# A change to a kernel

A Trainium2 kernel in Tile. Each change is traced through the code before it is run; then its result is given, and at the end why.

## The kernel

This version passes the check below.

~~~python
import math
from collections import deque
from contextlib import ExitStack
import concourse.bass as bass
import concourse.tile as tile
from concourse import mybir
from concourse.masks import make_identity
from concourse._compat import with_exitstack
F32 = mybir.dt.float32
F32R = mybir.dt.float32r
I32 = mybir.dt.int32
AF = mybir.ActivationFunctionType
ALU = mybir.AluOpType
AX = mybir.AxisListType
PSUM = bass.MemoryType.PSUM
DRAM = bass.MemoryType.DRAM
P = 128
EPS = 1e-6
N_HEADS = 16
NB = 512
def raw(ap):
    return ap.bitcast(F32)
class InOrder:
    def __init__(self, tc, engine):
        self.tc, self.engine, self.before = tc, engine, None
    def __getattr__(self, name):
        call = getattr(self.engine, name)
        def ordered(*args, **kwargs):
            made = call(*args, **kwargs)
            ins = getattr(made, "ins", made)
            if self.before is not None:
                self.tc.add_manual_dep(
                    ins,
                    self.before,
                    mybir.DependencyInfo(mybir.DependencyClass.NoSync, mybir.DependencyReason.DATA),
                    reason="order",
                )
            self.before = ins.name
            return made
        return ordered
class Filler:
    def __init__(self):
        self.items, self.pieces, self.loaded = deque(), deque(), False
    def add(self, item):
        self.items.append(item)
    def left(self):
        return len(self.pieces) + sum(len(pieces) for _, pieces in self.items)
    def step(self):
        if not self.pieces:
            if not self.items:
                return
            load, pieces = self.items.popleft()
            if not self.loaded:
                load()
            self.pieces.extend(pieces)
            self.loaded = bool(self.items)
            if self.items:
                self.items[0][0]()
        self.pieces.popleft()()
@with_exitstack
def tile_cond_transformer_block(
    ctx: ExitStack,
    tc: tile.TileContext,
    x: bass.AP,
    cond_t: bass.AP,
    mod_w: bass.AP,
    mod_b: bass.AP,
    qk_w: bass.AP,
    vo_w: bass.AP,
    ffn_w: bass.AP,
    out: bass.AP,
):
    nc = tc.nc
    pe = InOrder(tc, nc.tensor)
    dve = InOrder(tc, nc.vector)
    act = InOrder(tc, nc.scalar)
    B, L, D = x.shape
    NF = ffn_w.shape[0]
    C = D // P
    DH = D // N_HEADS
    HG = P // DH
    T = L // P
    NH = L // NB
    TB = NB // P
    NT = B * T
    NBLK = NT // TB
    SCALE = 1.0 / math.sqrt(DH)
    KROWS = 3 * DH
    const = ctx.enter_context(tc.tile_pool(name="const", bufs=1))
    dram = ctx.enter_context(tc.tile_pool(name="dram", bufs=1, space=DRAM))
    keep = ctx.enter_context(tc.tile_pool(name="keep", bufs=2))
    ps = ctx.enter_context(tc.tile_pool(name="ps", bufs=2, space=PSUM))
    ident = const.tile([P, P], F32, tag="ident", name="ident")
    make_identity(nc, ident)
    ones = const.tile([P, DH], F32, tag="ones", name="ones")
    dve.memset(ones, 1.0)
    ssq1 = const.tile([P, NT], F32, tag="ssq1", name="ssq1")
    inv1 = const.tile([P, NT], F32, tag="inv1", name="inv1")
    def dram_tile(shape, name: str):
        return dram.tile(shape, F32, tag=name, name=name)
    x1_d = [dram_tile([P, D], f"x1d{t}") for t in range(NT)]
    ffn_d = [dram_tile([P, 2, 3 * D], f"ffnd{f}") for f in range(NF)]
    mod_d = [dram_tile([B, 2, D], f"modd{n}") for n in range(2)]
    def x_rows(ap: bass.AP, t: int):
        return ap[t // T, (t % T) * P : (t % T + 1) * P, :]
    urgent, lazy, count = [], [], {}
    def later(call, tiles, slow: bool = False):
        (lazy if slow else urgent).append((call, {id(t): t for t in tiles}))
    def run(queue, w):
        queue.remove(w)
        w[0]()
    def fresh(pool, shape, dtype, tag: str, name: str, bufs: int):
        tiles = count.setdefault(tag, [])
        if len(tiles) >= bufs:
            for queue in (urgent, lazy):
                for w in [w for w in queue if id(tiles[-bufs]) in w[1]]:
                    run(queue, w)
        tiles.append(pool.tile(shape, dtype, tag=tag, name=name, bufs=bufs))
        return tiles[-1]
    def bank(name: str, shape=(P, NB)):
        return fresh(ps, list(shape), F32, "w", name, 2)
    def tick():
        for queue in (urgent, lazy):
            if queue:
                run(queue, queue[0])
                return
    def flush(until=lambda: False):
        while (urgent or lazy) and not until():
            tick()
    def split(hi, lo, src):
        act.copy(hi, src)
        dve.tensor_tensor(lo, src, raw(hi), ALU.subtract)
    def inverse_rms(r, ssq, name: str):
        n = ssq.shape[1]
        v, w = (const.tile([P, NT], F32, tag=f"rs{k}", name=f"{name}_{k}")[:, :n] for k in range(2))
        dve.tensor_scalar(v, ssq, 1.0 / D, EPS, ALU.mult, ALU.add)
        half = w.bitcast(I32)
        dve.tensor_scalar(half, v.bitcast(I32), 1, None, ALU.logical_shift_right)
        dve.tensor_scalar(r.bitcast(I32), half, -1.0, float(0x5F3759DF), ALU.mult, ALU.add)
        for _ in range(4):
            dve.tensor_tensor(w, r, r, ALU.mult)
            dve.tensor_tensor(w, w, v, ALU.mult)
            dve.tensor_scalar(w, w, -0.5, 1.5, ALU.mult, ALU.add)
            dve.tensor_tensor(r, r, w, ALU.mult)
    def condition(sb, norm: int, b: int, name: str):
        gb = sb.tile([P, 2, D], F32, tag="gb", name=f"gb{name}", bufs=1)
        nc.sync.dma_start(
            out=gb.rearrange("p s d -> p (s d)"),
            in_=mod_d[norm][b : b + 1].rearrange("o s d -> o (s d)").to_broadcast([P, 2 * D]),
        )
        return gb
    def scaled(xt, inv, gb):
        dve.scalar_tensor_tensor(xt, xt, inv, gb[:, 0], ALU.mult, ALU.mult)
        nc.gpsimd.tensor_tensor(xt, xt, gb[:, 1], ALU.add)
    def turned(norm: int, t: int, xn, yh, yl, done: set):
        pt = bank(f"pn{norm}_{t}", (P, C, P))
        for c in range(C):
            pe.transpose(pt[:, c], xn[:, c * P : (c + 1) * P], ident)
        act.copy(yh, pt)
        def rest():
            dve.tensor_tensor(yl, pt, raw(yh), ALU.subtract)
            done.add((norm, t))
        later(rest, (pt,))
    def three(out_ap, wh, wl, mh, ml, first: bool, last: bool):
        pe.matmul(out_ap, wl, mh, start=first, stop=False)
        pe.matmul(out_ap, wh, ml, start=False, stop=False)
        pe.matmul(out_ap, wh, mh, start=False, stop=last)
    turned_t = set()
    def need(norm: int, block: int):
        flush(lambda: all((norm, block * TB + i) in turned_t for i in range(TB)))
    fill = Filler()
    def fill_step():
        tick()
        fill.step()
    phase = ExitStack()
    phase_ps = ExitStack()
    early = ExitStack()
    sb = phase.enter_context(tc.tile_pool(name="sb", bufs=2))
    pj = early.enter_context(tc.tile_pool(name="pj", bufs=2, side="right"))
    ps_st = phase_ps.enter_context(tc.tile_pool(name="ps_st", bufs=2, space=PSUM))
    ps_s = phase_ps.enter_context(tc.tile_pool(name="ps_s", bufs=3, space=PSUM))
    ps_av = phase_ps.enter_context(tc.tile_pool(name="ps_av", bufs=1, space=PSUM))
    EB = 3
    kst = [sb.tile([P, HG, L], F32R, tag=f"kst{i}", name=f"kst{i}", bufs=1) for i in range(2)]
    for k in kst:
        nc.gpsimd.memset(raw(k[KROWS : KROWS + 1]), 1.0)
    qk_d, o_d, v_d = {}, {}, {}
    for b in range(B):
        for h in range(NH):
            o_d[b, h] = dram_tile([P, C, 2, NB], f"od{b}_{h}")
            for hg in range(C):
                for which in range(2):
                    qk_d[b, hg, which, h] = dram_tile([2, DH, HG, NB], f"qkd{b}_{hg}_{which}_{h}")
        v_d[b] = dram_tile([P, T, D], f"vd{b}")
    wqk_d = {(i, hg): dram_tile([P, 2 * D], f"wqkd{i}_{hg}") for i in range(2) for hg in range(C)}
    made = set()
    stored = set()
    got = {}
    yT, gbs = {}, {}
    def item_norm(b: int, h: int):
        xt = []
        t0 = b * T + h * TB
        def load():
            for i in range(TB):
                xt.append(pj.tile([P, D], F32, tag="xt", name=f"xt{t0 + i}", bufs=TB))
                nc.sync.dma_start(out=xt[i], in_=x_rows(x, t0 + i))
            if h == 0 and b:
                gbs[b] = condition(pj, 0, b, f"1_{b}")
        def begin():
            if b == 0:
                for i in range(TB):
                    scr = fresh(sb, [P, D], F32, "stage", f"sq1_{t0 + i}", 2)
                    act.activation(scr, xt[i], AF.Square, accum_out=ssq1[:, t0 + i : t0 + i + 1])
                inverse_rms(inv1[:, t0 : t0 + TB], ssq1[:, t0 : t0 + TB], f"ir1_{h}")
            yT[b, h] = pj.tile([P, 2, C, NB], F32R, tag="yT", name=f"yT{b}_{h}", bufs=2)
            prepare(0)
            prepare(1)
        def prepare(i: int):
            scaled(xt[i], inv1[:, t0 + i : t0 + i + 1], gbs[b])
        def one(i: int):
            if i + 2 < TB:
                prepare(i + 2)
            cols = slice(i * P, (i + 1) * P)
            turned(0, t0 + i, xt[i], yT[b, h][:, 0, :, cols], yT[b, h][:, 1, :, cols], turned_t)
        return load, [begin] + [lambda i=i: one(i) for i in range(TB)]
    def item_qk(b: int, hg: int, which: int):
        wt, pp = [], {}
        def load():
            name = f"{b}_{hg}_{which}"
            wt.append(pj.tile([P, 2, C, P], F32R, tag="wqk", name=f"wqk{name}", bufs=2))
            flat = wt[0].rearrange("p s c m -> p (s c m)")
            if (which, hg) in made:
                nc.sync.dma_start(out=raw(flat), in_=wqk_d[which, hg])
            else:
                made.add((which, hg))
                st = fresh(sb, [P, D], F32, "stage", f"st{name}", 2)
                nc.sync.dma_start(out=st, in_=qk_w[which, hg])
                split(flat[:, :D], flat[:, D:], st)
                nc.sync.dma_start(out=wqk_d[which, hg], in_=raw(flat))
        def piece(h: int, c: int):
            if c == 0:
                pp[h] = bank(f"pqk{b}_{hg}_{which}_{h}")
            need(0, b * NH + h)
            w, y = wt[0], yT[b, h]
            three(pp[h], w[:, 0, c], w[:, 1, c], y[:, 0, c], y[:, 1, c], c == 0, c == C - 1)
            if c < C - 1:
                return
            e = fresh(sb, [P, 2, NB], F32R, "e", f"qke{b}_{hg}_{which}_{h}", EB)
            scale = 1.0 if which else SCALE
            act.mul(e[:, 0], pp[h], scale)
            def rest():
                dve.scalar_tensor_tensor(e[:, 1], pp[h], scale, raw(e[:, 0]), ALU.mult, ALU.subtract)
                for j in range(HG):
                    nc.sync.dma_start(
                        out=qk_d[b, hg, which, h][:, :, j, :].rearrange("s p n -> p s n"),
                        in_=raw(e[j * DH : (j + 1) * DH]),
                    )
                if h == NH - 1:
                    stored.add((b, hg, which))
            later(rest, (pp[h], e))
        return load, [lambda h=h, c=c: piece(h, c) for h in range(NH) for c in range(C)]
    def item_vo(i: int):
        st = {}
        def fetch(c: int):
            if c < C:
                st[c] = fresh(sb, [P, D], F32, "stage", f"stvo{i}_{c}", 2)
                nc.sync.dma_start(out=st[c], in_=vo_w[i, c])
        def load():
            got[i] = keep.tile([P, 2, C, D], F32R, tag="wvo", name=f"wvo{i}", bufs=1)
            fetch(0)
        def piece(c: int):
            fetch(c + 1)
            split(got[i][:, 0, c], got[i][:, 1, c], st[c])
        return load, [lambda c=c: piece(c) for c in range(C)]
    def item_v(b: int, t: int):
        pp = []
        def piece(c: int):
            if c == 0:
                pp.append(bank(f"pv{b}_{t}"))
            need(0, b * NH + t // TB)
            wt, y = got[0], yT[b, t // TB]
            cols = slice(t % TB * P, (t % TB + 1) * P)
            three(pp[0], y[:, 0, c, cols], y[:, 1, c, cols], wt[:, 0, c], wt[:, 1, c], c == 0, c == C - 1)
            if c == C - 1:
                ve = fresh(keep, [P, D], F32, "xo", f"ve{b}_{t}", 2)
                act.copy(ve, pp[0])
                nc.sync.dma_start(out=v_d[b][:, t, :], in_=ve)
                if t == T - 1:
                    stored.add((b, "v"))
        return lambda: None, [lambda c=c: piece(c) for c in range(C)]
    def item_out(b: int, t: int):
        o, r, pp = [], [], []
        def load():
            assert (b, t // TB, "o") in stored
            o.append(keep.tile([P, C, 2, P], F32R, tag="ot", name=f"ot{b}_{t}"))
            cols = slice(t % TB * P, (t % TB + 1) * P)
            nc.sync.dma_start(
                out=raw(o[0]).rearrange("p c s n -> p (c s) n"),
                in_=o_d[b, t // TB][:, :, :, cols].rearrange("p c s n -> p (c s) n"),
            )
            r.append(fresh(keep, [P, D], F32, "xo", f"xo{b}_{t}", 2))
            nc.sync.dma_start(out=r[0], in_=x_rows(x, b * T + t))
        def piece(c: int):
            if c == 0:
                pp.append(bank(f"po{b}_{t}"))
            wt = got[1]
            three(pp[0], o[0][:, c, 0], o[0][:, c, 1], wt[:, 0, c], wt[:, 1, c], c == 0, c == C - 1)
            if c == C - 1:
                def rest():
                    dve.tensor_tensor(r[0], pp[0], r[0], ALU.add)
                    nc.sync.dma_start(out=x1_d[b * T + t], in_=r[0])
                    stored.add((b, t, "x1"))
                later(rest, (pp[0], r[0]))
        return load, [lambda c=c: piece(c) for c in range(C)]
    def split_ffn(f: int, a: int):
        st = fresh(sb, [P, D], F32, "stage", f"fst{f}_{a}", 2)
        nc.sync.dma_start(out=st, in_=ffn_w[f, :, a * D : (a + 1) * D])
        e = fresh(sb, [P, 2, D], F32R, "e", f"fse{f}_{a}", EB)
        act.copy(e[:, 0], st)
        def rest():
            dve.tensor_tensor(e[:, 1], st, raw(e[:, 0]), ALU.subtract)
            nc.sync.dma_start(out=ffn_d[f][:, :, a * D : (a + 1) * D], in_=raw(e))
        later(rest, (st, e), True)
    def square(t: int):
        st = fresh(sb, [P, D], F32, "stage", f"xs{t}", 2)
        nc.sync.dma_start(out=st, in_=x_rows(x, t))
        act.activation(st, st, AF.Square, accum_out=ssq1[:, t : t + 1])
        if t == NT - 1:
            inverse_rms(inv1[:, T:], ssq1[:, T:], "ir1")
    units = [(b, hg, h) for b in range(B) for hg in range(C) for h in range(NH)]
    NU = len(units)
    qst, vt = {}, {}
    def load_k(b: int, hg: int):
        assert (b, hg, 1) in stored
        k = kst[(b * C + hg) % 2]
        for h in range(NH):
            cols = slice(h * NB, (h + 1) * NB)
            src = qk_d[b, hg, 1, h].rearrange("s p j n -> (s p) j n")
            nc.sync.dma_start(out=raw(k[0:DH, :, cols]), in_=src[0:DH])
            nc.sync.dma_start(out=raw(k[DH:KROWS, :, cols]), in_=src)
    def load_v(b: int, hg: int):
        assert (b, "v") in stored
        vt[b, hg] = sb.tile([P, T, P], F32, tag="vt", name=f"vt{b}_{hg}")
        nc.sync.dma_start(out=vt[b, hg], in_=v_d[b][:, :, hg * P : (hg + 1) * P])
    def load_q(u: int):
        b, hg, h = units[u]
        q = sb.tile([P, HG, NB], F32R, tag="qst", name=f"qst{u}", bufs=3)
        assert (b, hg, 0) in stored
        src = qk_d[b, hg, 0, h].rearrange("s p j n -> (s p) j n")
        nc.sync.dma_start(out=raw(q[0 : 2 * DH]), in_=src)
        nc.sync.dma_start(out=raw(q[2 * DH : KROWS]), in_=src[0:DH])
        qst[u] = q
    nmax = {}
    NM = HG * TB * NH
    LEAD = 2 * HG
    def max_pass(n: int):
        u, n = divmod(n, NM)
        if u >= NU:
            return
        b, hg, _ = units[u]
        if n == 0:
            nmax[u] = sb.tile([P, 2, HG * TB], F32, tag="nmax", name=f"nmax{u}")
        half, j, qt = n % NH, n // NH // TB, n // NH % TB
        s = ps_s.tile([P, NB], F32, tag="s", name=f"s{u}_{n}")
        pe.matmul(
            s,
            qst[u][0:KROWS, j, qt * P : (qt + 1) * P],
            kst[(b * C + hg) % 2][0:KROWS, j, half * NB : (half + 1) * NB],
            start=True,
            stop=True,
        )
        dve.tensor_reduce(nmax[u][:, half, n // NH : n // NH + 1], s, AX.X, ALU.max, negate=True)
        if n == NM - 1:
            nm = sb.tile([P, HG * TB], F32, tag="nm", name=f"nm{u}")
            dve.tensor_tensor(nm, nmax[u][:, 0], nmax[u][:, 1], ALU.min)
            nmax[u] = nm
    def max_rows(u: int):
        pm = bank(f"pm{u}", (P, P))
        pe.transpose(pm[0 : HG * TB], nmax[u], ident)
        row = sb.tile([HG * TB, P], F32R, tag="row", name=f"row{u}")
        act.copy(row, pm[0 : HG * TB])
        rm = dram_tile([1, HG * NB], f"rm{u}")
        nc.sync.dma_start(out=rm.rearrange("o (p n) -> (o p) n", n=P), in_=raw(row))
        nc.sync.dma_start(out=raw(qst[u][KROWS : KROWS + 1]).rearrange("o j n -> o (j n)"), in_=rm)
    probs, accs, avs, recs = {}, {}, {}, {}
    def weights(u: int, k: int, j: int):
        b, hg, _ = units[u]
        if j == 0:
            probs[u, k] = fresh(sb, [P, HG, NB], F32, "prob", f"prob{u}_{k}", 3)
        st = ps_st.tile([P, NB], F32, tag="st", name=f"st{u}_{k}_{j}")
        pe.matmul(
            st,
            kst[(b * C + hg) % 2][0 : KROWS + 1, j, k * P : (k + 1) * P],
            qst[u][0 : KROWS + 1, j, :],
            start=True,
            stop=True,
        )
        act.activation(probs[u, k][:, j], st, AF.Exp)
    summed_t = set()
    POOLED = {k: HG for k in range(T)} | {4: 3, 5: 3, 6: 3, 7: 2}
    def summed(u: int, k: int):
        p = probs[u, k]
        if k == 0:
            return
        if k == 1:
            accs[u] = sb.tile([P, HG, NB], F32, tag="acc", name=f"acc{u}", bufs=1)
        a = accs[u]
        n = POOLED[k]
        nc.gpsimd.tensor_tensor(a[:, :n], (a if k > 1 else probs[u, 0])[:, :n], p[:, :n], ALU.add)
        for j in range(n, HG):
            def add(j=j):
                dve.tensor_tensor(a[:, j], a[:, j], p[:, j], ALU.add)
                summed_t.add((u, k, j))
            later(add, (p,), True)
    def weighted(u: int, k: int):
        b, hg, h = units[u]
        if k == 0:
            avs[u] = ps_av.tile([P, NB], F32, tag="av", name=f"av{u}")
        for j in range(HG):
            pe.matmul(
                avs[u][j * DH : (j + 1) * DH],
                vt[b, hg][:, k, j * DH : (j + 1) * DH],
                probs[u, k][:, j],
                start=(k == 0),
                stop=(k == T - 1),
            )
        if k == T - 1:
            a = fresh(sb, [P, NB], F32, "avs", f"avs{u}", 1)
            act.copy(a, avs[u])
            avs[u] = a
    def normalize_sums(u: int):
        flush(lambda: all((u, k, j) in summed_t for k in POOLED for j in range(POOLED[k], HG)))
        pp = bank(f"psum{u}")
        for j in range(HG):
            pe.matmul(pp[j * DH : (j + 1) * DH], ones, accs[u][:, j], start=True, stop=True)
        sums = sb.tile([P, NB], F32, tag="sums", name=f"sums{u}", bufs=1)
        act.copy(sums, pp)
        few = sb.tile([P, NB // DH], F32, tag="few", name=f"few{u}")
        sd = dram_tile([HG, NB], f"sd{u}")
        for j in range(HG):
            nc.sync.dma_start(out=sd[j : j + 1], in_=sums[j * DH : j * DH + 1])
        nc.sync.dma_start(out=few, in_=sd.rearrange("j (p f) -> (j p) f", p=DH))
        recs[u] = few
    def normalize_inverse(u: int):
        few = recs[u]
        dve.reciprocal(few, few)
        rd = dram_tile([P, NB // DH], f"rd{u}")
        nc.sync.dma_start(out=rd, in_=few)
        recs[u] = fresh(sb, [P, NB], F32, "recb", f"recb{u}", 1)
        for j in range(HG):
            nc.sync.dma_start(
                out=recs[u][j * DH : (j + 1) * DH],
                in_=rd[j * DH : (j + 1) * DH].rearrange("(o p) f -> o (p f)", o=1).to_broadcast([DH, NB]),
            )
    def normalize(u: int):
        b, hg, h = units[u]
        o, rec = avs[u], recs[u]
        def scale():
            dve.tensor_tensor(o, o, rec, ALU.mult)
            e = fresh(sb, [P, 2, NB], F32R, "e", f"oe{u}", EB)
            act.copy(e[:, 0], o)
            def rest():
                dve.tensor_tensor(e[:, 1], o, raw(e[:, 0]), ALU.subtract)
                nc.sync.dma_start(out=o_d[b, h][:, hg], in_=raw(e))
                if hg == C - 1:
                    stored.add((b, h, "o"))
            later(rest, (o, e), True)
        later(scale, (o, rec), True)
    fh, flo, y2T, acc, twice = {}, {}, {}, {}, {}
    pools = {}
    def load_hi(f: int):
        fh[f] = pools["early" if f < 2 else "late"].tile([P, 3, D], F32R, tag=f"fh{f}", name=f"fh{f}", bufs=1)
        nc.sync.dma_start(out=raw(fh[f]).rearrange("p a d -> p (a d)"), in_=ffn_d[f][:, 0])
    def load_lo(n: int, f: int):
        lo = pools["early"].tile([P, 2, D], F32R, tag="gl", name=f"gl{n}_{f}")
        nc.sync.dma_start(out=raw(lo).rearrange("p a d -> p (a d)"), in_=ffn_d[f][:, 1, : 2 * D])
        lo2 = pools["early"].tile([P, D], F32R, tag="ol", name=f"ol{n}_{f}")
        nc.sync.dma_start(out=raw(lo2), in_=ffn_d[f][:, 1, 2 * D :])
        flo[n, f] = lo, lo2
    def item_norm2(n: int):
        xt, got2 = [], {}
        t0 = n * TB
        def load():
            pool = pools["early"]
            for i in range(TB):
                xt.append(pool.tile([P, D], F32, tag="x1", name=f"x1_{t0 + i}", bufs=TB))
                assert (t0 // T, t0 % T + i, "x1") in stored
                nc.sync.dma_start(out=xt[i], in_=x1_d[t0 + i])
            got2["gb"] = condition(pool, 1, n * TB // T, f"2_{n}")
        def begin():
            pool = pools["early"]
            ssq = pool.tile([P, TB], F32, tag="ssq", name=f"ssq2_{n}")
            got2["inv"] = pool.tile([P, TB], F32, tag="inv", name=f"inv2_{n}")
            for i in range(TB):
                scr = pool.tile([P, D], F32, tag="scr", name=f"sq2_{t0 + i}", bufs=1)
                act.activation(scr, xt[i], AF.Square, accum_out=ssq[:, i : i + 1])
            inverse_rms(got2["inv"], ssq, f"ir2_{n}")
            where = pools["late" if n % 2 else "early"]
            y2T[n] = where.tile([P, 2, C, NB], F32R, tag="y2T", name=f"y2T{n}", bufs=1)
            prepare(0)
            prepare(1)
        def prepare(i: int):
            scaled(xt[i], got2["inv"][:, i : i + 1], got2["gb"])
        def one(i: int):
            if i + 2 < TB:
                prepare(i + 2)
            cols = slice(i * P, (i + 1) * P)
            turned(1, t0 + i, xt[i], y2T[n][:, 0, :, cols], y2T[n][:, 1, :, cols], turned_t)
        return load, [begin] + [lambda i=i: one(i) for i in range(TB)]
    def item_residual(n: int):
        x1t = []
        def load():
            for i in range(TB):
                t = n * TB + i
                x1t.append(pools["early"].tile([P, D], F32, tag="x1", name=f"xb{t}", bufs=TB))
                nc.sync.dma_start(out=x1t[i], in_=x1_d[t])
                twice[t] = pools["late"].tile([P, D], F32, tag="xr", name=f"xr{t}", bufs=TB)
                nc.sync.dma_start(out=twice[t], in_=x_rows(x, t))
        def add():
            for i in range(TB):
                r = twice[n * TB + i]
                nc.gpsimd.tensor_tensor(r, r, x1t[i], ALU.add)
        return load, [add]
    def hidden(n: int, f: int, h, e):
        parts = []
        need(1, n)
        y = y2T[n]
        lo = flo[n, f][0]
        for a in range(2):
            pp = ps_h.tile([P, NB], F32, tag="h", name=f"ph{n}_{f}_{a}")
            for c in range(C):
                cols = slice(c * P, (c + 1) * P)
                three(pp, fh[f][:, a, cols], lo[:, a, cols], y[:, 0, c], y[:, 1, c], c == 0, c == C - 1)
            parts.append(pp)
        gate, hid = parts
        act.activation(h, gate, AF.Sigmoid)
        dve.tensor_tensor(h, gate, h, ALU.mult)
        dve.tensor_tensor(h, hid, h, ALU.mult)
        act.copy(e[:, 0], h)
        nc.gpsimd.tensor_tensor(e[:, 1], h, raw(e[:, 0]), ALU.subtract)
        return e
    def accumulate(n: int, f: int, e):
        if f == 0:
            acc[n] = [ps_acc.tile([P, D], F32, tag=f"acc{i}", name=f"acc{n}_{i}") for i in range(TB)]
        lo = flo[n, f][1]
        for i in range(TB):
            cols = slice(i * P, (i + 1) * P)
            three(acc[n][i], e[:, 0, cols], e[:, 1, cols], fh[f][:, 2], lo, f == 0, f == NF - 1)
            if f == NF - 1:
                t = n * TB + i
                res = twice.pop(t)
                dve.tensor_tensor(res, acc[n][i], res, ALU.add)
                nc.sync.dma_start(out=x_rows(out, t), in_=res)
    def item_switch():
        def switch():
            early.close()
            pools["early"] = ctx.enter_context(
                tc.tile_pool(name="early", bufs=2, side="right", reuse_waits="tile")
            )
            for f in range(2):
                load_hi(f)
                load_lo(0, f)
        return lambda: None, [switch]
    def both(*calls):
        return lambda: [call() for call in calls]
    def second_norm(n, k, q):
        kq = k[1][:C] + q[1][:C]
        pieces = n[1][:1]
        for i in range(TB):
            pieces += kq[2 * i : 2 * i + 2] + [n[1][1 + i]]
        return pieces + k[1][C:] + q[1][C:]
    def item_next(b: int):
        k, q, n = item_qk(b, C - 1, 1), item_qk(b, C - 1, 0), item_norm(b + 1, 0)
        n2, k2, q2 = item_norm(b + 1, 1), item_qk(b + 1, 0, 1), item_qk(b + 1, 0, 0)
        kq = k[1][C:] + q[1][C:]
        pieces = [both(q[0], k[1][0])] + k[1][1:C] + q[1][:C] + n[1][:1] + kq[:C]
        for i in range(TB):
            pieces += [both(n[1][1 + i], k2[0]) if i == 0 else n[1][1 + i], kq[C + i]]
        then = second_norm(n2, k2, q2)
        pieces[-1] = both(n2[0], pieces[-1])
        return lambda: (k[0](), n[0]()), pieces + [both(q2[0], then[0])] + then[1:]
    condT = const.tile([P, B], F32, tag="condT", name="condT")
    nc.scalar.dma_start(out=condT, in_=cond_t)
    n0 = item_norm(0, 0)
    n1, k0, q0 = item_norm(0, 1), item_qk(0, 0, 1), item_qk(0, 0, 0)
    n0[0]()
    modw = sb.tile([P, 4, D], F32, tag="prob", name="modw", bufs=3)
    modb = sb.tile([P, 4, D], F32, tag="prob", name="modb", bufs=3)
    for n in range(2):
        cols = slice(2 * n, 2 * n + 2)
        flat = slice(2 * n * D, (2 * n + 2) * D)
        nc.scalar.dma_start(out=modw[:, cols].rearrange("p s d -> p (s d)"), in_=mod_w[:, flat])
        nc.scalar.dma_start(
            out=modb[:, cols].rearrange("p s d -> p (s d)"), in_=mod_b[:, flat].to_broadcast([P, 2 * D])
        )
    cond0 = const.tile([P, P], F32, tag="cond0", name="cond0")
    dve.tensor_copy(cond0, condT[:, 0:1].to_broadcast([P, P]))
    gbs[0] = pj.tile([P, 2, D], F32, tag="gb", name="gb1_0", bufs=1)
    for s in range(2):
        pm = bank(f"pgb{s}")
        pe.matmul(pm, cond0, modw[:, s], start=True, stop=True)
        dve.tensor_tensor(gbs[0][:, s], pm, modb[:, s], ALU.add)
    item_w = item_vo(0)
    for item in (k0, q0, n1):
        item[0]()
    def conditions():
        rows = sb.tile([B, 4, D], F32, tag="prob", name="modr", bufs=3)
        for s in range(4):
            pm = bank(f"pmod{s}")
            pe.matmul(pm[0:B], condT, modw[:, s], start=True, stop=True)
            dve.tensor_tensor(rows[:, s], pm[0:B], modb[0:B, s], ALU.add)
        for n in range(2):
            nc.sync.dma_start(out=mod_d[n], in_=rows[:, 2 * n : 2 * n + 2])
    item_w[0]()
    for call in n0[1] + second_norm(n1, k0, q0):
        tick()
        call()
    flush()
    load_k(0, 0)
    load_q(0)
    for call in item_w[1]:
        call()
    for t in range(T):
        fill.add(item_v(0, t))
    for which in (1, 0):
        fill.add(item_qk(0, 1, which))
    todo = fill.left()
    done = 0
    for n in range(NM):
        if n == 0:
            for _ in range(2 * C):
                fill_step()
                done += 1
        max_pass(n)
        while done < 2 * C + (n + 1) * (todo - 2 * C - 8) // NM:
            fill_step()
            done += 1
    load_q(1)
    max_rows(0)
    load_v(0, 0)
    while done < todo:
        fill_step()
        done += 1
    conditions()
    flush()
    for n in range(NM, NM + LEAD):
        max_pass(n)
    for b in range(B):
        if b:
            for t in range(T):
                fill.add(item_v(b, t))
            if b == B - 1:
                fill.add(item_vo(1))
        for hg in range(1 if b else 2, C - 1 if b < B - 1 else C):
            for which in (1, 0):
                fill.add(item_qk(b, hg, which))
        if b < B - 1:
            fill.add(item_next(b))
    fill.add(item_switch())
    for b in range(B - 1):
        for t in range(T):
            fill.add(item_out(b, t))
    fill.add(item_norm2(0))
    total = fill.left()
    spent = 0
    squares = deque(range(T, NT))
    chunks = deque((f, a) for f in range(NF) for a in range(3))
    for u, (b, hg, h) in enumerate(units):
        nxt = divmod(b * C + hg + 1, C)
        for k in range(T):
            step = u * T + k
            due = -(-(step + 1) * total // (NU * T))
            for j in range(HG):
                tick()
                weights(u, k, j)
                max_pass(step * HG + j + NM + LEAD)
                if j == 1:
                    if u and k == 0:
                        summed(u - 1, T - 1)
                    if u and k == 4:
                        normalize_inverse(u - 1)
                    if u and k == 6:
                        normalize(u - 1)
                    if k == 6 and u + 1 < NU:
                        max_rows(u + 1)
                    if k:
                        weighted(u, k - 1)
                    elif u:
                        weighted(u - 1, T - 1)
                elif spent < due:
                    fill.step()
                    spent += 1
                if u and (k, j) == (1, 3):
                    normalize_sums(u - 1)
                if j == 0 and k:
                    summed(u, k - 1)
                if j in (1, 3) and squares:
                    square(squares.popleft())
                if j == 1 and u >= 3 and chunks and k % 4 == 1:
                    split_ffn(*chunks.popleft())
            if k == 1 and h == 0 and nxt[0] < B:
                load_k(*nxt)
            if k == 2 and h == 1 and nxt[0] < B:
                load_v(*nxt)
            if k == 3 and u + 2 < NU:
                load_q(u + 2)
    summed(NU - 1, T - 1)
    flush()
    weighted(NU - 1, T - 1)
    phase_ps.close()
    ps_h = ctx.enter_context(tc.tile_pool(name="ps_h", bufs=2, space=PSUM, reuse_waits="tile"))
    ps_acc = ctx.enter_context(tc.tile_pool(name="ps_acc", bufs=1, space=PSUM, reuse_waits="tile"))
    def hidden_in(pool, th: str, te: str, n: int, f: int, bufs: int = 2):
        h = fresh(pool, [P, NB], F32, th, f"h{n}_{f}", 2)
        e = fresh(pool, [P, 2, NB], F32R, te, f"he{n}_{f}", bufs)
        return hidden(n, f, h, e)
    e0 = hidden_in(sb, "stage", "e", 0, 0, EB)
    normalize_sums(NU - 1)
    normalize_inverse(NU - 1)
    e1 = hidden_in(sb, "stage", "e", 0, 1, EB)
    accumulate(0, 0, e0)
    normalize(NU - 1)
    flush()
    accumulate(0, 1, e1)
    phase.close()
    pools["late"] = late = ctx.enter_context(tc.tile_pool(name="late", bufs=2, reuse_waits="tile"))
    before = None
    for t in range(T):
        fill.add(item_out(B - 1, t))
    for n in range(NBLK):
        if n + 1 < NBLK:
            fill.add(item_norm2(n + 1))
        fill.add(item_residual(n))
        start = 2 if n == 0 else 0
        for f in range(start, NF):
            if n == 0:
                load_hi(f)
            load_lo(n, f)
            e = hidden_in(late, "h", "he", n, f)
            if before is not None:
                accumulate(*before)
            before = (n, f, e)
            tick()
            for _ in range(-(-fill.left() // max(NF - 2 - f, 1))):
                fill_step()
    accumulate(*before)
def kernel(**inputs):
    import numpy as np
    import concourse.bacc as bacc
    from concourse.bass_utils import run_bass_kernel_spmd
    given = {k.removeprefix("L0_cond_"): np.asarray(a) for k, a in inputs.items()}
    x = given["x"]
    D = x.shape[2]
    C = D // P
    NF = given["gate_w"].shape[0] // P
    norms = ("g1", "b1", "g2", "b2")
    def blocks(w, n):
        return w.reshape(n, P, C, P).transpose(0, 3, 2, 1).reshape(n, P, D)
    arrays = {
        "x": x,
        "cond_t": given["cond_256"].T,
        "mod_w": np.concatenate([given[f"{n}w"].T for n in norms], axis=1),
        "mod_b": np.concatenate([given[f"{n}b"] for n in norms])[None],
        "qk_w": np.stack([blocks(given[w], C) for w in ("Wq", "Wk")]),
        "vo_w": np.stack([given[w].T.reshape(C, P, D) for w in ("Wv", "Wo")]),
        "ffn_w": np.concatenate(
            [
                blocks(given["gate_w"], NF),
                blocks(given["hid_w"], NF),
                given["out_w"].reshape(D, NF, P).transpose(1, 2, 0),
            ],
            axis=2,
        ),
    }
    arrays = {f"in_{k}": np.ascontiguousarray(a) for k, a in arrays.items()}
    nc = bacc.Bacc("TRN2", target_bir_lowering=False, num_devices=1)
    args = [
        nc.dram_tensor(k, a.shape, mybir.dt.from_np(a.dtype), kind="ExternalInput").ap() for k, a in arrays.items()
    ]
    args.append(nc.dram_tensor("out", x.shape, F32, kind="ExternalOutput").ap())
    with tile.TileContext(nc, schedule_with_timeline_sim=True) as tc:
        tile_cond_transformer_block(tc, *args)
    return run_bass_kernel_spmd(nc, [arrays], core_ids=[0]).results[0]["out"]
~~~

## The check

Each version is built for the chip and then run in the instruction-level simulator with its race detector on. The run must end, and the outputs must be finite and agree with the reference within bounds. A version can fail by a data race, a semaphore race, a deadlock, NaN or inf, wrong values, a read of memory that it has not written, or a refusal by the build. The simulator fills memory that was never written with NaN and refuses most reads of bytes that still belong to an earlier tile. Tile gives a tile its slot at its first write; tiles of one tag take their slots in the order in which the code first writes them, while other ready work may be reordered; a deadlock over slots is found when the kernel is built.

## Change 1, to the kernel above

~~~diff
--- before.py
+++ after.py
@@ -397,7 +397,7 @@
         )
         act.activation(probs[u, k][:, j], st, AF.Exp)
     summed_t = set()
-    POOLED = {k: HG for k in range(T)} | {4: 3, 5: 3, 6: 3, 7: 2}
+    POOLED = {k: HG for k in range(T)} | {1: 3, 4: 3, 5: 3, 6: 3, 7: 2}
     def summed(u: int, k: int):
         p = probs[u, k]
         if k == 0:
~~~

### Trace

1. The single hunk adds `1: 3` to `POOLED`, so `POOLED[1]` goes from `HG` to 3. It touches `summed` (the GpSimd add into `accs[u]`, tag "acc", `bufs=1`), the deferred `add` on VectorE, `summed_t`, the `lazy` queue, the `flush` in `normalize_sums`, and the "prob" tag through `fresh`.

2. Shapes. `bank` tiles are `(P, NB)` and `item_v` writes a `D`-wide output into one, so D = 512. Then C = 4, DH = 512/16 = 32, HG = 128/32 = 4, KROWS = 96. `max_pass` uses `nmax[u][:, 0]` and `[:, 1]`, so NH = 2, L = 1024, T = 8, matching keys 4..7. `accs[u]` is `[128, 4, 512]` fp32.

3. `summed` by hand, u = 0, before the change.
- k = 0: returns at once; nothing is written.
- k = 1: `accs[u] = sb.tile(...)`, n = 4, `nc.gpsimd.tensor_tensor(a[:, :n], (a if k > 1 else probs[u, 0])[:, :n], p[:, :n], ALU.add)` writes a[:, 0:4] = probs[0,0] + probs[0,1]. This is the first write of all four heads. `range(4, 4)` is empty.
- k = 4: n = 3, GpSimd accumulates heads 0..2, VectorE adds head 3 in place, onto data written since k = 1.
- k = 7: n = 2, VectorE adds heads 2 and 3.

4. The same after the change, k = 1. n = 3, so GpSimd writes only a[:, 0:3]. `range(3, 4)` gives j = 3 and queues `dve.tensor_tensor(a[:, j], a[:, j], p[:, j], ALU.add)`. Its first input is a[:, 3], bytes 6144..8191 of each partition's row. The selection of `probs[u, 0]` exists only in the GpSimd line, not in `add`. Question: who writes a[:, 3] of `acc0` before its first read? No memset, DMA or copy names `accs[u]`; the only writers are these two lines in `summed`.

5. Which instruction reads a[:, 3] first? `summed(0, 1)` is called at k = 2, j = 0 (`if j == 0 and k: summed(u, k - 1)`), after that trip's `tick()`. `add` goes to `lazy`. The ticks at j = 1, 2, 3 of k = 2 and j = 0 of k = 3 run urgent work first, then lazy. Two cases:
- `add` is traced by one of those ticks: VectorE reads a[:, 3] with no earlier write.
- It is still queued at k = 3, j = 0, when `summed(0, 2)` runs with `POOLED[2]` = 4: GpSimd reads a[:, 0:4], head 3 included, still unwritten.
Both orders read a[:, 3] before any instruction writes it under the name `acc0`.

6. What do those bytes hold at u = 0? The "acc" tag in `sb` has one slot, and `acc0` is its first tile. `sb` is opened at the start, and no pool closed before it, so no earlier tile owned these bytes. They are never-written memory, which the simulator fills with NaN. NaN + p[:, 3] is NaN, and the adds at k = 2..7 keep it NaN.

7. Following the NaN. `normalize_sums(0)` runs at u = 1, (k, j) = (1, 3): `pe.matmul(pp[j * DH : (j + 1) * DH], ones, accs[u][:, j], ...)` puts NaN in partitions 96..127 for j = 3. It passes through `sums`, `sd`, `few`, `dve.reciprocal`, `recb`, then `dve.tensor_tensor(o, o, rec, ALU.mult)`, `o_d[0, 0][:, 0]`. `item_out` contracts over these partitions, so `x1_d[0..3]` become NaN across all columns and so does `out`.

8. u = 1 onward. `acc1` takes the same slot at its first write, in `summed(1, 1)` at u = 1, k = 2, which covers heads 0..2 only. The read of a[:, 3] then hits bytes last written under `acc0`, a read the simulator refuses as still belonging to an earlier tile. This read is reached on every schedule. It comes before `normalize_inverse(0)` (k = 4) and `normalize(0)` (k = 6) in trace order, long before any NaN reaches `out`. The NaN itself already exists inside `acc0` from unit 0, though.

9. Remaining places. The `flush` in `normalize_sums` now also needs `(u, 1, 3)` in `summed_t`; `add` records it, so the condition is met. `later(add, (p,), True)` names `probs[u, 1]`, so `fresh` forces it before the third-next "prob" tile: no slot cycle. Operands are fp32 SBUF starting at partition 0 on VectorE, which is legal. Space is unchanged. Even with zeroed memory, head 3's sum would lack `probs[u, 0][:, 3]`, giving wrong values.

10. Weighing. The first fault is the read of a[:, 3] of `acc0`, never written, certain on every schedule; it yields NaN silently if the simulator only fills. The NaN on the way is the close rival. The refused stale read at u = 1 stops the run before any output is compared, and both reads are of the same kind. The forecast is a failure by a read of unwritten or stale memory in `accs`.

Verdict before the run: it reads memory that it has not written, or goes out of bounds (chance of passing: 2 in 100).

### Result

The version read memory that it had not written, or went out of bounds.

~~~text
RuntimeError: Attempt to read data for sbuf tensor acc0_994 (id: 88) accessed memory that's uninitialized
~~~

## Trying a fix

Steps 4 to 6 found this fault: `acc0_994` is `accs[0]`, whose head 3 nobody writes before `add` reads it. With `1: 3`, `add` must take head 3 of `probs[u, 0]` at k = 1, and `later` must name that tile, since its slot is reused.

~~~diff
--- before.py
+++ after.py
@@ -407,10 +407,11 @@
         a = accs[u]
         n = POOLED[k]
-        nc.gpsimd.tensor_tensor(a[:, :n], (a if k > 1 else probs[u, 0])[:, :n], p[:, :n], ALU.add)
+        src = a if k > 1 else probs[u, 0]
+        nc.gpsimd.tensor_tensor(a[:, :n], src[:, :n], p[:, :n], ALU.add)
         for j in range(n, HG):
             def add(j=j):
-                dve.tensor_tensor(a[:, j], a[:, j], p[:, j], ALU.add)
+                dve.tensor_tensor(a[:, j], src[:, j], p[:, j], ALU.add)
                 summed_t.add((u, k, j))
-            later(add, (p,), True)
+            later(add, (p, src), True)
     def weighted(u: int, k: int):
         b, hg, h = units[u]
~~~

At k = 1 the VectorE `add` now writes head 3 from two written tiles. The new risk is a late `add`, but `fresh` for `probs[u, 3]` runs any queued call naming `probs[u, 0]`, and `weights(u, 3, 0)` precedes `summed(u, 2)`, whose GpSimd line reads all four heads. The extra slot wait points backwards in trace order, so a deadlock is unlikely. Space is unchanged. Chance of passing: 93 in 100.

The patched version passed the check.

The pass bears out the missing first write of head 3. The edits to the GpSimd line, to `add` and to `later` ran only together, so it does not prove the `later` edit alone, and the patched version was not run on a chip. The patch cures the fault and keeps `1: 3`. With it, `probs[u, 0]` stays in use until the `add` at k = 1 has read it.

## Why change 1 failed

The message shows that this read of an unwritten part of a tile was refused, not passed on as NaN. Before the change, `POOLED[1]` = `HG` had GpSimd write all four heads before any in-place add.

By the code, a chip would be harmed too (not run): head 3's softmax sum would start from leftover SBUF bytes and lack `probs[u, 0][:, 3]`.

The trace in hindsight. Steps 4 and 5 decided it.

Step 6 is false for this run in "NaN + p[:, 3] is NaN": the read was refused, so step 7's path never ran.
Step 8 is false in "This read is reached on every schedule": the run ended at `acc0`, before `acc1`. Its "The NaN itself already exists inside `acc0` from unit 0" holds only for the fill in the never-written bytes: the refused read produced no sum.
Step 10 is false in "The refused stale read at u = 1 stops the run": the u = 0 read stops it.

The result settles the doubt "if the simulator only fills". Step 2 inferred unprinted shapes (D = 512, NH = 2), which fit the code. The patched version does not have step 9's second fault, the missing `probs[u, 0][:, 3]`.

To carry over. When a split table moves part of an accumulator's first step from one engine's path to another's, check that the new path also initialises its slice instead of adding in place. Check too that a deferred call lists every tile from `fresh` that it now reads, since `fresh` hands that tile's slot out again; `accs[u]` does not come from `fresh` and needs no such entry.
